# Flamingo block: cross-attention with a gate, then top-1 expert feed-forward

A Trainium2 kernel in raw Bass, and a series of changes to it. Each change is traced through the code, then its result is given.

The first part runs a software pipeline over groups of token tiles: the tensor engine transposes tokens, scores them against folded keys, attends and computes router logits, while the vector, scalar and GpSimd queues do the norms, masks, softmax and PSUM copies, and the sync queue stores the resulting rows to `rows`. Tokens are then sorted by expert with one-hot matmuls, which leave per-tile index lists and gate values, and the small integer `tables` are copied from a transpose of `tab`. The second part loops over sorted tiles: GpSimd gathers rows and scatters results by indirect DMA, and the tensor engine multiplies by expert weights held as a high and a low float32r part in two alternating slots. After the first expert's, weight pieces pass through `staging` into `w_hi` and `w_lo` while the previous expert's tiles run. Every queue is ordered against the others by counting semaphores whose wait values follow the group, tile or piece number.

## The inputs

The reference program's inputs, by name, type and shape:

~~~text
x: float32 [4, 1024, 256]
ctx_1024: float32 [4, 77, 256]
fside_1xSxS2_0: float32 [1, 1024, 77]
g_xattn: float32 [1]
g_ffn: float32 [1]
L0_xattn_W1: float32 [256, 256]
L0_xattn_b1: float32 [256]
L0_xattn_W2: float32 [256, 256]
L0_xattn_b2: float32 [256]
L0_ffn_router_w: float32 [256, 8]
L0_ffn_router_b: float32 [8]
L0_ffn_w1: float32 [8, 256, 2048]
L0_ffn_w2: float32 [8, 1024, 256]
~~~

## The kernel

This version passes the check below. Parts that the changes do not touch are left out, as marked.

~~~python
from contextlib import ExitStack
import concourse.bass as bass
from concourse import mybir
FP32 = mybir.dt.float32
FP32R = mybir.dt.float32r
I32 = mybir.dt.int32
ALU = mybir.AluOpType
ACT = mybir.ActivationFunctionType
AX = mybir.AxisListType
P = 128
def flamingo_block(nc, x, ctx_kv, mask, g_xattn, g_ffn, w1, b1, w2, b2, router_w, router_b, e_w1, e_w2, out):
    B, S, D = x.shape
    KEYS = ctx_kv.shape[1]
    E, _, F2 = e_w1.shape
    F = F2 // 2
    DC = D // P
    NG = S // P
    N = B * S
    NT = N // P
    KB = B * KEYS
    EPS = 1e-5
    SCALE = float(D) ** -0.5
    ROW = D + 2
    MIN_TILES = 3
    PIECES = 3
    PW = F2
    EW = PIECES * PW
    MAXT = NT + MIN_TILES * (E - 1)
    COLS = MAXT + 2
    HALF = 512
    HC = HALF // P
    HOT = 8
    RES = 4
    XR = 4
    assert DC == 2 and F == 2 * HALF and (F // P) * D == PW and D * F2 == DC * P * PW
    x_groups = x.rearrange("b (s p) d -> s p b d", p=P)
    mask_groups = mask.rearrange("a (s p) k -> p (a s) k", p=P)
    out_rows = out.rearrange("b s d -> (b s) d")
    rows = nc.dram_tensor("residual_rows", (N, ROW), FP32).ap()
    rows_groups = rows.rearrange("(b s p) c -> s p b c", b=B, p=P)
    e_w1_pieces = e_w1.rearrange("e (k p) n -> (e k) p n", p=P)
    e_w2_pieces = e_w2.rearrange("e (c p) n -> e p c n", p=P)
    with ExitStack() as top:
        def buffers(stack, make):
            return lambda name, shape, dt=FP32: stack.enter_context(make(name, shape, dt))
        sb = buffers(top, nc.sbuf_tensor)
        def sem(name):
            return top.enter_context(nc.semaphore(name))
        w_hi = sb("w_hi", [P, 2 * EW], FP32R)
        w_lo = sb("w_lo", [P, 2 * EW], FP32R)
        staging = sb("staging", [P, PIECES * PW])
        ident = sb("ident", [P, P])
        col_of_tile = sb("col_of_tile", [P, COLS])
        tanh_g = sb("tanh_g", [P, 2])
        idx_gather = sb("idx_gather", [P, COLS], I32)
        idx_scatter = sb("idx_scatter", [P, COLS], I32)
        gate_sorted = sb("gate_sorted", [P, COLS])
        tables = sb("tables", [4, P], I32)
        tile_expert, tile_first, tile_piece, last_sorted = (tables[r:r + 1, :] for r in range(4))
        part1 = ExitStack()
        sb1 = buffers(part1, nc.sbuf_tensor)
# ... lines 62 to 234 left out
        NB = NT // HOT
        W_CHUNK = PW // 2
        N_CHUNK = PIECES * PW // W_CHUNK
        block = top.enter_context(nc.Block())
        @block.sync
        def _(sp):
            sp.dma_start(ctx_in[:], ctx_kv.rearrange("b k d -> k b d")).then_inc(proj_loaded, 16)
            sp.dma_start(w1_in[:], w1.rearrange("(c p) d -> p c d", p=P)).then_inc(proj_loaded, 16)
            sp.dma_start(w2_in[:], w2.rearrange("(c p) d -> p c d", p=P)).then_inc(proj_loaded, 16)
            with nc.allow_non_contiguous_dma(reason="small vectors"):
                sp.dma_start(b1_in[:], b1.rearrange("(c p) -> p c", p=P)).then_inc(proj_loaded, 16)
                sp.dma_start(b2_in[:], b2.rearrange("(c p) -> p c", p=P)).then_inc(proj_loaded, 16)
            sp.dma_start(x_in[:, 0], x_groups[0]).then_inc(x_loaded[0], 16)
            sp.dma_start(gates_in[:, 0:1], g_xattn.partition_broadcast(P)).then_inc(misc_loaded, 16)
            sp.dma_start(gates_in[:, 1:2], g_ffn.partition_broadcast(P)).then_inc(misc_loaded, 16)
            sp.dma_start(mask_in[:], mask_groups).then_inc(misc_loaded, 16)
            sp.dma_start(router_in[:], router_w.rearrange("(c p) e -> p c e", p=P)).then_inc(misc_loaded, 16)
            sp.dma_start(router_b_all[:], router_b.partition_broadcast(P)).then_inc(misc_loaded, 16)
            for g in range(1, XR):
                sp.dma_start(x_in[:, g], x_groups[g]).then_inc(x_loaded[g], 16)
            for k in range(DC):
                if k:
                    sp.wait_ge(piece_loaded, 16 * k)
                sp.dma_start(staging[:, k * PW:(k + 1) * PW], e_w1_pieces[k]).then_inc(piece_loaded, 16)
            sp.wait_ge(piece_loaded, 16 * DC)
            sp.dma_start(staging[:, DC * PW:EW].rearrange("p (c n) -> p c n", n=D), e_w2_pieces[0]).then_inc(piece_loaded, 16)
            for g in range(NG):
                if g + XR < NG:
                    sp.wait_ge(x1_ready, 2 * (g + 1))
                    sp.dma_start(x_in[:, g % XR], x_groups[g + XR]).then_inc(x_loaded[g % XR], 16)
                sp.wait_ge(rstd2_ready, g + 1)
                sp.dma_start(rows_groups[g], x_row[:, g % 2]).then_inc(rows_stored[g % 2], 16)
            for p in range(PIECES, E * PIECES):
                e, k = divmod(p, PIECES)
                sp.wait_ge(w_ready, p + 1 - PIECES)
                sp.wait_ge(piece_loaded, 16 * p)
                at = staging[:, k * PW:(k + 1) * PW]
                if k < DC:
                    sp.dma_start(at, e_w1_pieces[e * DC + k]).then_inc(piece_loaded, 16)
                else:
                    sp.dma_start(at.rearrange("p (c n) -> p c n", n=D), e_w2_pieces[e]).then_inc(piece_loaded, 16)
        @block.gpsimd
        def _(pool):
            step = [0]
            def link(instruction):
                step[0] += 1
                instruction.then_inc(pool_step, 1)
                pool.wait_ge(pool_step, step[0])
            link(nc.gpsimd.memset(ident[:], 0.0))
            nc.gpsimd.affine_select(out=ident[:], in_=ident[:], compare_op=ALU.not_equal, fill=1.0, base=0,
                                    pattern=[[-1, P]], channel_multiplier=1).then_inc(consts_ready, 1)
            nc.gpsimd.memset(mean_of[:], 1.0 / D)
            nc.gpsimd.memset(minus_half[:], -0.5).then_inc(consts_ready, 1)
            def norm1(g):
                r = g % 2
                pool.wait_ge(mv1_ready, g + 1)
                if g >= 2:
                    pool.wait_ge(masked_ready, g - 1)
                link(nc.gpsimd.tensor_scalar(var_eps[:, 0, r], mv1[:, r, :, 1], EPS, None, ALU.add))
                nc.gpsimd.tensor_tensor(out=rstd1[:, r], in0=var_eps[:, 0, r], in1=minus_half[:],
                                        op=ALU.pow).then_inc(rstd1_ready, 1)
            def mask1(g):
                if g == 0:
                    pool.wait_ge(misc_loaded, 80)
                    pool.wait_ge(bias_ready, 1)
                if g >= 2:
                    pool.wait_ge(masked_ready, g - 1)
                nc.gpsimd.tensor_tensor(out=mask_c[:, g % 2], in0=bias_c[:].rearrange("p (b k) -> p b k", b=B),
                                        in1=mask_in[:, g:g + 1, :].to_broadcast([P, B, KEYS]),
                                        op=ALU.add).then_inc(mask_c_ready, 1)
            def norm2(g):
                r = g % 2
                pool.wait_ge(mv2_ready, g + 1)
                link(nc.gpsimd.tensor_scalar(var_eps[:, 1, r], mv2[:, r, :, 1], EPS, None, ALU.add))
                link(nc.gpsimd.tensor_tensor(out=rstd2[:, g], in0=var_eps[:, 1, r], in1=minus_half[:], op=ALU.pow))
                nc.gpsimd.tensor_copy(x_row[:, r, :, D + 1], rstd2[:, g])
                nc.gpsimd.tensor_tensor(out=x_row[:, r, :, D], in0=mv2[:, r, :, 0], in1=rstd2[:, g],
                                        op=ALU.mult).then_inc(rstd2_ready, 1)
            def low0(c):
                pool.wait_ge(w_hi_ready, c + 1)
                at = slice(c * W_CHUNK, (c + 1) * W_CHUNK)
                lo = nc.gpsimd.tensor_tensor(out=w_lo[:, at], in0=staging[:, at], in1=w_hi[:, at].bitcast(FP32),
                                             op=ALU.subtract)
                if c % 2:
                    lo.then_inc(w_ready, 1)
            norm1(0)
            mask1(0)
            for i in range(1, NG + 2):
                if i < NG:
                    norm1(i)
                    mask1(i)
                if 0 <= i - 2 < NG:
                    norm2(i - 2)
                if 0 <= i - 2 < N_CHUNK:
                    low0(i - 2)
            rstep = [0]
            def rlink(instruction):
                rstep[0] += 1
                instruction.then_inc(route_pool, 1)
                pool.wait_ge(route_pool, rstep[0])
            rlink(nc.gpsimd.memset(before[:], 1.0))
            nc.gpsimd.affine_select(out=before[:], in_=before[:], compare_op=ALU.is_gt, fill=0.0, base=0,
                                    pattern=[[1, P]], channel_multiplier=-1)
            nc.gpsimd.memset(ones[:], 1.0)
            nc.gpsimd.memset(ones_wide[:], 1.0)
            nc.gpsimd.iota(part_iota[:], [[0, 1]], base=0, channel_multiplier=1, allow_small_or_imprecise_dtypes=True)
            nc.gpsimd.iota(slot_iota[:], [[1, P]], base=0, channel_multiplier=0, allow_small_or_imprecise_dtypes=True)
            nc.gpsimd.iota(expert_m8[:], [[1, E]], base=-E, channel_multiplier=0, allow_small_or_imprecise_dtypes=True)
            nc.gpsimd.iota(token_mN[:].rearrange("p (g b) -> p g b", b=B), [[P, NG], [S, B]], base=-N,
                           channel_multiplier=1, allow_small_or_imprecise_dtypes=True)
            nc.gpsimd.iota(col_of_tile[:], [[1, COLS]], base=0, channel_multiplier=0,
                           allow_small_or_imprecise_dtypes=True).then_inc(consts_ready, 1)
            pool.wait_ge(pos_ready, 1)
            pool.wait_ge(consts_ready, 3)
            for t in range((NB - 1) * HOT, NT):
                last = nc.gpsimd.tensor_scalar(slot_hot[:, t], slot_iota[:], pos_f[:, 1, t:t + 1], None, ALU.is_equal)
            last.then_inc(pool_slot_hot, 1)
            pool.wait_ge(lists_ready, 2)
            pool.wait_ge(tables_ready, 1)
            for i in range(2):
                pool.wait_ge(rows_stored[i], 16 * (NG // 2))
            last_tile = pool.value_load(last_sorted[:, 0:1], min_val=E * MIN_TILES - 1, max_val=MAXT - 1)
            total = pool.snap(last_tile + 1)
            def last_row(t):
                return N - 1 if isinstance(t, int) else pool.snap((t >> 6) + (N - 1))
            def gather(t, now):
                nc.gpsimd.tensor_copy(idx_now[:, 0:1], idx_gather[:, bass.ds(t, 1)]).then_inc(idx_now_ready, 1)
                pool.wait_ge(idx_now_ready, now + 1)
                pool.indirect_dma_start(x_sorted[:], None, rows, bass.IndirectOffsetOnAxis(ap=idx_now[:, 0:1], axis=0),
                                        bounds_check=last_row(t), oob_is_err=False).then_inc(gathered, 16)
            def scatter(t, now):
                pool.wait_ge(out_ready, t + 2)
                nc.gpsimd.tensor_copy(idx_now[:, 1:2], idx_scatter[:, bass.ds(t, 1)]).then_inc(idx_now_ready, 1)
                pool.wait_ge(idx_now_ready, now + 1)
                pool.indirect_dma_start(out_rows, bass.IndirectOffsetOnAxis(ap=idx_now[:, 1:2], axis=0), out_tile[:],
                                        None, bounds_check=last_row(t), oob_is_err=False).then_inc(scattered, 16)
            def low_part(t):
                piece = pool.value_load(tile_piece[:, bass.ds(t, 1)], min_val=0, max_val=E * PIECES - 1)
                with pool.If(piece > 0):
                    src = pool.snap((piece % PIECES) * PW)
                    dst = pool.snap(((piece // PIECES) & 1) * EW + src)
                    pool.wait_ge(w_hi_ready, piece + (N_CHUNK - PIECES + 1))
                    nc.gpsimd.tensor_tensor(out=w_lo[:, bass.ds(dst, PW)], in0=staging[:, bass.ds(src, PW)],
                                            in1=w_hi[:, bass.ds(dst, PW)].bitcast(FP32), op=ALU.subtract).then_inc(w_ready, 1)
            for t in range(3):
                if t:
                    pool.wait_ge(xnorm_ready, t)
                    pool.wait_ge(res_ready, t)
                gather(t, t)
            low_part(0)
            with pool.Fori(1, total) as t:
                pool.wait_ge(xnorm_ready, t + 2)
                pool.wait_ge(res_ready, t + 2)
                gather(t + 2, t * 2 + 1)
                scatter(t - 1, t * 2 + 2)
                low_part(t)
            scatter(last_tile, total * 2 + 1)
            pool.wait_ge(gathered, total * 16 + 32)
            pool.wait_ge(scattered, total * 16)
        @block.scalar
        def _(act):
            act.wait_ge(misc_loaded, 80)
            nc.scalar.activation(tanh_g[:], gates_in[:], ACT.Tanh).then_inc(tanh_ready, 1)
            act.wait_ge(prep_pe, 1)
            nc.scalar.copy(w2_t[:], ps_q[0][:].rearrange("p (c d) -> p c d", c=DC)).then_inc(prep_sb, 1)
            act.wait_ge(prep_pe, 2)
            nc.scalar.copy(ctx_t[:, 0], ps_x[0][:, 0:KB]).then_inc(prep_sb, 1)
            act.wait_ge(prep_pe, 4)
            nc.scalar.copy(m_t[:], ps_p[:].rearrange("p (c d) -> p c d", c=DC)).then_inc(mt_ready, 1)
            act.wait_ge(prep_pe, 6)
            act.wait_ge(prep_dve, 4)
            nc.scalar.activation(kp_t[:, 0], ps_q[0][:, 0:KB], ACT.Identity, bias=bq[:, 0:1]).then_inc(prep_sb, 1)
            act.wait_ge(prep_pe, 8)
            nc.scalar.mul(keys_t[:, 0], ps_x[0][:, 0:KB], SCALE).then_inc(prep_sb, 1)
            def high0(c):
                if c % 2 == 0:
                    act.wait_ge(piece_loaded, 16 * (c // 2 + 1))
                at = slice(c * W_CHUNK, (c + 1) * W_CHUNK)
                nc.scalar.copy(w_hi[:, at], staging[:, at]).then_inc(w_hi_ready, 1)
            def copy_xt(g):
                act.wait_ge(xt1_psum, g + 1)
                if g:
                    act.wait_ge(scores_psum, g)
                for k in range(DC):
                    last = nc.scalar.copy(x_t[:, k], ps_q[k][:])
                last.then_inc(xt1_ready, 1)
            def copy_pt(g):
                act.wait_ge(pt_psum, g + 1)
                if g:
                    act.wait_ge(attn_psum, 2 * g)
                nc.scalar.copy(probs_t[:], ps_p[0:KEYS, :]).then_inc(pt_ready, 1)
            def copy_x1t(g):
                act.wait_ge(x1t_psum, g + 1)
                if g:
                    act.wait_ge(logits_psum, g)
                for k in range(DC):
                    last = nc.scalar.copy(x1_t[:, k], ps_x[k][:])
                last.then_inc(x1t_ready, 1)
            def softmax(g):
                r = g % 2
                act.wait_ge(max_ready, g + 1)
                if g >= 2:
                    act.wait_ge(pt_psum, g - 1)
                    act.wait_ge(inv_ready, g - 1)
                for b in range(B):
                    last = nc.scalar.activation(probs[:, r, b], masked[:, b], ACT.Exp, bias=neg_max[:, r, b:b + 1],
                                                accum_out=prob_sum[:, r, b:b + 1])
                last.then_inc(probs_ready, 1)
            copy_xt(0)
            for i in range(1, NG + 3):
                if i < NG:
                    copy_xt(i)
                if 0 <= i - 2 < NG:
                    copy_pt(i - 2)
                if 0 <= i - 3 < NG:
                    copy_x1t(i - 3)
                if i - 1 < NG:
                    softmax(i - 1)
                if i - 1 < N_CHUNK:
                    high0(i - 1)
            act.wait_ge(centered, 1)
            nc.scalar.activation(work_b[:], work_b[:], ACT.Exp).then_inc(gate_exp, 1)
            act.wait_ge(pos_ready, 1)
            act.wait_ge(consts_ready, 3)
            for n in range(1, NB - 1):
                for t in range(n * HOT, (n + 1) * HOT):
                    last = nc.scalar.activation(slot_hot[:, t], slot_iota[:], ACT.Abs, bias=pos_f[:, 1, t:t + 1], scale=-1.0)
# ... lines 462 to 465 left out
            act.wait_ge(tab_psum, 1)
            nc.scalar.copy(tables[:], ps_l[0:4, 0:P]).then_inc(tables_ready, 1)
            act.wait_ge(tables_ready, 1)
            last_tile = act.value_load(last_sorted[:, 0:1], min_val=E * MIN_TILES - 1, max_val=MAXT - 1)
            total = act.snap(last_tile + 1)
            def x_high(t):
                act.wait_ge(xt_psum, t + 1)
                nc.scalar.copy(xt_hi[:], px[:, 0:D].rearrange("p (k n) -> p k n", k=DC)).then_inc(xhi_ready, 1)
            def residual_copy(t):
                act.wait_ge(gathered, t * 16 + 16)
                act.wait_ge(gathered, t * 16 + 16)
                nc.scalar.copy(residual[:, bass.ds((t & (RES - 1)) * D, D)], x_sorted[:, 0:D]).then_inc(res_ready, 1)
            def gate_half(t, j, start):
                act.wait_ge(up_psum[j], t + 1)
                if not start:
                    act.wait_ge(hidden_ready[j], t)
                nc.scalar.activation(silu[:, j], pa[j][:], ACT.Silu).then_inc(silu_ready[j], 1)
            def h_high(t, j, start):
                act.wait_ge(ht_psum[j], t + 1)
                if not start:
                    act.wait_ge(down_psum[j], t + j)
                nc.scalar.copy(ht_hi[:, j], ph[j][:]).then_inc(hhi_ready[j], 1)
            residual_copy(0)
            x_high(0)
            def tile(t, start):
                gate_half(t, 0, start)
                residual_copy(t + 1)
                act.wait_ge(up_psum[1], t + 1)
                x_high(t + 1)
                gate_half(t, 1, start)
                piece = act.value_load(tile_piece[:, bass.ds(t, 1)], min_val=0, max_val=E * PIECES - 1)
                first = act.value_load(tile_first[:, bass.ds(t, 1)], min_val=0, max_val=MAXT)
                h_high(t, 0, start)
                with act.If(piece > 0):
                    slot = ((piece // PIECES) & 1) * EW
                    src = (piece % PIECES) * PW
                    act.wait_ge(down_psum[1], first + 1)
                    act.wait_ge(piece_loaded, (piece + 1) * 16)
                    act.wait_ge(piece_loaded, (piece + 1) * 16)
                    nc.scalar.copy(w_hi[:, bass.ds(slot + src, PW)], staging[:, bass.ds(src, PW)]).then_inc(w_hi_ready, 1)
                h_high(t, 1, start)
            tile(0, True)
            with act.Fori(1, total) as t:
                tile(t, False)
        @block.vector
        def _(dve):
            dve.wait_ge(proj_loaded, 80)
            nc.vector.tensor_reduce(w1_mean[:, 0], w1_in[:], AX.X, ALU.add).then_inc(prep_dve, 1)
            dve.wait_ge(prep_dve, 1)
            nc.vector.tensor_scalar(w1_mean[:, 1], w1_mean[:, 0], 1.0 / D, None, ALU.mult).then_inc(prep_dve, 1)
            dve.wait_ge(prep_dve, 2)
            nc.vector.tensor_tensor(out=w1_c[:], in0=w1_in[:], in1=w1_mean[:, 1].unsqueeze(2).to_broadcast([P, DC, D]),
                                    op=ALU.subtract).then_inc(prep_dve, 1)
            dve.wait_ge(prep_pe, 2)
            nc.vector.tensor_copy(ctx_t[:, 1], ps_x[1][:, 0:KB]).then_inc(prep_sb, 1)
            dve.wait_ge(tanh_ready, 1)
            nc.vector.tensor_scalar(values[:], ctx_in[:], tanh_g[0:KEYS, 0:1], None, ALU.mult)
            dve.wait_ge(prep_pe, 3)
            nc.vector.tensor_tensor(out=router_c[:], in0=router_in[:],
                                    in1=ps_o[:, 1, 0:E].unsqueeze(1).to_broadcast([P, DC, E]), op=ALU.subtract)
            dve.wait_ge(prep_pe, 4)
            nc.vector.tensor_tensor(out=bq[:], in0=ps_l[:, 0:DC], in1=b2_in[:], op=ALU.add).then_inc(prep_dve, 1)
            dve.wait_ge(prep_dve, 4)
            nc.vector.tensor_copy(bq_wide[:], bq[:].unsqueeze(2).to_broadcast([P, DC, P])).then_inc(prep_dve, 1)
# ... lines 530 to 533 left out
            def last_of_preparation():
                dve.wait_ge(prep_pe, 7)
                nc.vector.tensor_scalar(bias_c[:], ps_o[:].rearrange("p a d -> p (a d)")[:, 0:KB], SCALE, None,
                                        ALU.mult).then_inc(bias_ready, 1)
                dve.wait_ge(prep_pe, 8)
                nc.vector.tensor_scalar(keys_t[:, 1], ps_x[1][:, 0:KB], SCALE, None, ALU.mult).then_inc(prep_sb, 1)
            def stats1(g):
                r = g % 2
                dve.wait_ge(x_loaded[g % XR], 16 * (g // XR + 1))
                for b in range(B):
                    last = nc.vector.bn_stats(bn1[:, r, b], x_in[:, g % XR, b])
                last.then_inc(bn1_ready, 1)
                dve.wait_ge(bn1_ready, g + 1)
                if g >= 2:
                    dve.wait_ge(rstd1_ready, g - 1)
                for b in range(B):
                    last = nc.vector.bn_aggr(mv1[:, r, b], bn1[:, r, b])
                last.then_inc(mv1_ready, 1)
# ... lines 552 to 565 left out
            def invert_sums(g):
                r = g % 2
                dve.wait_ge(probs_ready, g + 1)
                nc.vector.reciprocal(prob_inv[:, r], prob_sum[:, r]).then_inc(inv_ready, 1)
                dve.wait_ge(inv_ready, g + 1)
            def add_attention(g, half):
                r = g % 2
                dve.wait_ge(attn_psum, 2 * g + half + 1)
                if half == 0 and g >= 2:
                    dve.wait_ge(rows_stored[r], 16 * (g // 2))
                    dve.wait_ge(x1t_psum, g - 1)
                for b in range(2 * half, 2 * half + 2):
                    last = nc.vector.scalar_tensor_tensor(out=x_row[:, r, b, 0:D], in0=ps_o[:, b % 2],
                                                          scalar=prob_inv[:, r, b:b + 1], in1=x_in[:, g % XR, b],
                                                          op0=ALU.mult, op1=ALU.add)
                last.then_inc(x1_ready, 1)
            def stats2(g):
                r = g % 2
                dve.wait_ge(x1_ready, 2 * (g + 1))
                for b in range(B):
                    last = nc.vector.bn_stats(bn2[:, r, b], x_row[:, r, b, 0:D])
                last.then_inc(bn2_ready, 1)
                dve.wait_ge(bn2_ready, g + 1)
                if g >= 2:
                    dve.wait_ge(rstd2_ready, g - 1)
                for b in range(B):
                    last = nc.vector.bn_aggr(mv2[:, r, b], bn2[:, r, b])
                last.then_inc(mv2_ready, 1)
            def keep_logits(g):
                dve.wait_ge(logits_psum, g + 1)
                nc.vector.tensor_copy(logits[:, g * B:(g + 1) * B], ps_l[:, 0:B * E].rearrange("p (b e) -> p b e", b=B)
                                      ).then_inc(logits_ready, 1)
# ... lines 598 to 613 left out
            def link(instruction):
                step[0] += 1
                instruction.then_inc(route_step, 1)
                dve.wait_ge(route_step, step[0])
            def over_experts(v):
                return v.unsqueeze(2).to_broadcast([P, NT, E])
            def over_tiles(v):
                return v.unsqueeze(1).to_broadcast([P, NT, E])
# ... lines 622 to 626 left out
            link(nc.vector.tensor_reduce(best[:], logits[:], AX.X, ALU.max))
            nc.vector.tensor_tensor(out=work_b[:], in0=logits[:], in1=over_experts(best[:]), op=ALU.subtract).then_inc(centered, 1)
            link(nc.vector.tensor_tensor(out=work_a[:], in0=logits[:], in1=over_experts(best[:]), op=ALU.is_equal))
            dve.wait_ge(consts_ready, 3)
            link(nc.vector.tensor_tensor(out=work_a[:], in0=work_a[:], in1=over_tiles(expert_m8[:]), op=ALU.mult))
            link(nc.vector.tensor_reduce(first[:], work_a[:], AX.X, ALU.min))
            nc.vector.tensor_tensor(out=onehot[:].rearrange("p e t -> p t e"), in0=over_tiles(expert_m8[:]),
                                    in1=over_experts(first[:]), op=ALU.is_equal).then_inc(onehot_ready, 1)
            dve.wait_ge(gate_exp, 1)
            link(nc.vector.tensor_reduce(best[:], work_b[:], AX.X, ALU.add))
# ... lines 637 to 690 left out
            dve.wait_ge(lists_step, 1)
            nc.vector.tensor_scalar(idx_gather[:], ps_s[:, 0:COLS], float(N), float(N - 1), ALU.add, ALU.min).then_inc(lists_ready, 1)
            nc.vector.tensor_scalar(idx_scatter[:], ps_s[:, 0:COLS], float(N), None, ALU.add)
            nc.vector.tensor_copy(gate_sorted[:], ps_s[:, COLS:2 * COLS]).then_inc(lists_ready, 1)
            dve.wait_ge(lists_ready, 2)
            dve.wait_ge(tables_ready, 1)
            last_tile = dve.value_load(last_sorted[:, 0:1], min_val=E * MIN_TILES - 1, max_val=MAXT - 1)
            total = dve.snap(last_tile + 1)
            def norm(t):
                dve.wait_ge(gathered, t * 16 + 16)
                if not (isinstance(t, int) and t == 0):
                    dve.wait_ge(xt_psum, t)
                nc.vector.tensor_scalar(x_norm[:], x_sorted[:, 0:D], x_sorted[:, D + 1:D + 2], x_sorted[:, D:D + 1],
                                        ALU.mult, ALU.subtract).then_inc(xnorm_ready, 1)
            def x_low(t):
                dve.wait_ge(xhi_ready, t + 1)
                nc.vector.tensor_tensor(out=xt_lo[:], in0=px[:, 0:D].rearrange("p (k n) -> p k n", k=DC),
                                        in1=xt_hi[:].bitcast(FP32), op=ALU.subtract).then_inc(xlo_ready, 1)
            def multiply(t, j, start):
                dve.wait_ge(silu_ready[j], t + 1)
                if not start:
                    dve.wait_ge(ht_psum[j], t)
                nc.vector.tensor_tensor(out=hidden[:, j], in0=pg[j][:], in1=silu[:, j], op=ALU.mult
                                        ).then_inc(hidden_ready[j], 1)
            def h_low(t, j):
                dve.wait_ge(hhi_ready[j], t + 1)
                nc.vector.tensor_tensor(out=ht_lo[:, j], in0=ph[j][:], in1=ht_hi[:, j].bitcast(FP32),
                                        op=ALU.subtract).then_inc(hlo_ready[j], 1)
            def finish(t):
                if not (isinstance(t, int) and t == 0):
                    dve.wait_ge(scattered, t * 16)
                dve.wait_ge(down_psum[1], t + 2)
                nc.vector.scalar_tensor_tensor(out=out_tile[:], in0=py[:, 0:D], scalar=gate_sorted[:, bass.ds(t, 1)],
                                               in1=residual[:, bass.ds((t & (RES - 1)) * D, D)], op0=ALU.mult,
                                               op1=ALU.add).then_inc(out_ready, 1)
            def tile(t, start):
                multiply(t, 0, start)
                norm(t + 1)
                x_low(t + 1)
                multiply(t, 1, start)
                h_low(t, 0)
                if not start:
                    finish(t - 1)
                h_low(t, 1)
            dve.sem_inc(out_ready, 1)
            norm(0)
            x_low(0)
            tile(0, True)
            tile(1, False)
            with dve.Fori(2, total) as t:
                tile(t, False)
            finish(last_tile)
        @block.tensor
        def _(pe):
            mm = nc.tensor.matmul
            pe.wait_ge(proj_loaded, 80)
            pe.wait_ge(consts_ready, 1)
            for k in range(DC):
                for oc in range(DC):
                    last = nc.tensor.transpose(ps_q[0][:, k * D + oc * P:k * D + (oc + 1) * P],
                                               w2_in[:, oc, k * P:(k + 1) * P], ident[:])
            last.then_inc(prep_pe, 1)
            for dc in range(DC):
                for b in range(B):
                    last = nc.tensor.transpose(ps_x[dc][:, b * KEYS:(b + 1) * KEYS], ctx_in[:, b, dc * P:(dc + 1) * P],
                                               ident[0:KEYS, 0:KEYS])
            last.then_inc(prep_pe, 1)
            pe.wait_ge(misc_loaded, 80)
            pe.wait_ge(consts_ready, 2)
            for k in range(DC):
                last = mm(ps_o[:, 1, 0:E], mean_of[:], router_in[:, k], start=k == 0, stop=k == DC - 1)
            last.then_inc(prep_pe, 1)
            pe.wait_ge(prep_sb, 3)
            for oc in range(DC):
                for k in range(DC):
                    mm(ps_l[:, oc:oc + 1], w2_t[:, k, oc * P:(oc + 1) * P], b1_in[:, k:k + 1], start=k == 0,
                       stop=k == DC - 1)
            for dc in range(DC):
                for k in range(DC):
                    last = mm(ps_p[:, dc * D:(dc + 1) * D], w1_in[:, k, dc * P:(dc + 1) * P], w2_t[:, k], start=k == 0,
                              stop=k == DC - 1)
            last.then_inc(prep_pe, 1)
            pe.wait_ge(prep_dve, 3)
            for oc in range(DC):
                for k in range(DC):
                    last = mm(ps_s[:, oc * D:(oc + 1) * D], w2_t[:, k, oc * P:(oc + 1) * P], w1_c[:, k], start=k == 0,
                              stop=k == DC - 1)
            last.then_inc(prep_pe, 1)
            pe.wait_ge(mt_ready, 1)
            for oc in range(DC):
                for k in range(DC):
                    last = mm(ps_q[oc][:, 0:KB], m_t[:, k, oc * P:(oc + 1) * P], ctx_t[:, k], start=k == 0, stop=k == DC - 1)
            last.then_inc(prep_pe, 1)
            pe.wait_ge(prep_sb, 6)
            pe.wait_ge(prep_dve, 5)
            for k in range(DC):
                last = mm(ps_o[:].rearrange("p a d -> p (a d)")[:, 0:KB], bq_wide[:, k], kp_t[:, k], start=k == 0,
                          stop=k == DC - 1)
            last.then_inc(prep_pe, 1)
            for dc in range(DC):
                for k in range(DC):
                    last = mm(ps_x[dc][:, 0:KB], m_c[:, k, dc * P:(dc + 1) * P], kp_t[:, k], start=k == 0, stop=k == DC - 1)
            last.then_inc(prep_pe, 1)
            def transpose_tokens(g):
                pe.wait_ge(x_loaded[g % XR], 16 * (g // XR + 1))
                if g:
                    pe.wait_ge(xt1_ready, g)
                for k in range(DC):
                    for b in range(B):
                        last = nc.tensor.transpose(ps_q[k][:, b * P:(b + 1) * P], x_in[:, g % XR, b, k * P:(k + 1) * P],
                                                   ident[:])
                last.then_inc(xt1_psum, 1)
            def transpose_probs(g):
                pe.wait_ge(probs_ready, g + 1)
                if g:
                    pe.wait_ge(pt_ready, g)
                for b in range(B):
                    last = nc.tensor.transpose(ps_p[0:KEYS, b * P:(b + 1) * P], probs[:, g % 2, b], ident[:])
                last.then_inc(pt_psum, 1)
            def transpose_x1(g):
                pe.wait_ge(x1_ready, 2 * (g + 1))
                if g:
                    pe.wait_ge(x1t_ready, g)
                for k in range(DC):
                    for b in range(B):
                        last = nc.tensor.transpose(ps_x[k][:, b * P:(b + 1) * P], x_row[:, g % 2, b, k * P:(k + 1) * P],
                                                   ident[:])
                last.then_inc(x1t_psum, 1)
            def scores(g):
                pe.wait_ge(xt1_ready, g + 1)
                if g:
                    pe.wait_ge(masked_ready, g)
                for b in range(B):
                    for k in range(DC):
                        last = mm(ps_s[:, b * KEYS:(b + 1) * KEYS], x_t[:, k, b * P:(b + 1) * P],
                                  keys_t[:, k, b * KEYS:(b + 1) * KEYS], start=k == 0, stop=k == DC - 1)
                last.then_inc(scores_psum, 1)
            def attend(g, half):
                if half == 0:
                    pe.wait_ge(pt_ready, g + 1)
                if g or half:
                    pe.wait_ge(x1_ready, 2 * g + half)
                for b in range(2 * half, 2 * half + 2):
                    last = mm(ps_o[:, b % 2], probs_t[:, b * P:(b + 1) * P], values[:, b], start=True, stop=True)
                last.then_inc(attn_psum, 1)
            def route_logits(g):
                pe.wait_ge(x1t_ready, g + 1)
                if g:
                    pe.wait_ge(logits_ready, g)
                for b in range(B):
                    for k in range(DC):
                        last = mm(ps_l[:, b * E:(b + 1) * E], x1_t[:, k, b * P:(b + 1) * P], router_c[:, k],
                                  start=k == 0, stop=k == DC - 1)
                last.then_inc(logits_psum, 1)
            transpose_tokens(0)
            pe.wait_ge(prep_sb, 8)
            for i in range(1, NG + 3):
                if i < NG:
                    transpose_tokens(i)
                if i - 1 < NG:
                    scores(i - 1)
                if 0 <= i - 2 < NG:
                    transpose_probs(i - 2)
                if 0 <= i - 3 < NG:
                    transpose_x1(i - 3)
                if 0 <= i - 2 < NG:
                    attend(i - 2, 0)
                if 0 <= i - 3 < NG:
                    route_logits(i - 3)
                if 0 <= i - 2 < NG:
                    attend(i - 2, 1)
            pe.wait_ge(onehot_ready, 1)
            pe.wait_ge(consts_ready, 3)
            hot = onehot[:].rearrange("p e t -> p (e t)")
            mm(ps_q[0][:, 0:E * NT], before[:], hot, start=True, stop=True)
            mm(ps_q[1][:, 0:E * NT], ones[:], hot, start=True, stop=True).then_inc(ranks_psum, 1)
            pe.wait_ge(tab_ready, 1)
            nc.tensor.transpose(ps_l[0:4, 0:P], tab[:], ident[:]).then_inc(tab_psum, 1)
            for n in range(NB):
                if 0 < n < NB - 1:
                    pe.wait_ge(act_slot_hot, n)
# ... lines 872 to 874 left out
                for t in range(n * HOT, (n + 1) * HOT):
                    last = mm(ps_s[:, 0:2 * COLS], slot_hot[:, t], tile_hot[:, t].rearrange("p v c -> p (v c)"),
                              start=t == 0, stop=t == NT - 1)
            last.then_inc(lists_step, 1)
            pe.wait_ge(lists_ready, 2)
            pe.wait_ge(tables_ready, 1)
            last_tile = pe.value_load(last_sorted[:, 0:1], min_val=E * MIN_TILES - 1, max_val=MAXT - 1)
            total = pe.snap(last_tile + 1)
            def transpose_x(t):
                pe.wait_ge(xnorm_ready, t + 1)
                for k in range(DC):
                    last = nc.tensor.transpose(px[:, k * P:(k + 1) * P], x_norm[:, k * P:(k + 1) * P], ident[:])
                last.then_inc(xt_psum, 1)
            def up(t, j, slot):
                if j == 0:
                    pe.wait_ge(xlo_ready, t + 1)
                n = 0
                for k in range(DC):
                    for xt, ws in ((xt_hi, (w_hi, w_lo)), (xt_lo, (w_hi,))):
                        for w in ws:
                            for ps, col in ((pa[j], j * HALF), (pg[j], F + j * HALF)):
                                last = mm(ps[:], xt[:, k], w[:, bass.ds(slot + (k * PW + col), HALF)], start=n == 0,
                                          stop=n == 3 * DC - 1)
                            n += 1
                last.then_inc(up_psum[j], 1)
            def transpose_h(t, j, start=False):
                pe.wait_ge(hidden_ready[j], t + 1)
                if j == 0 and not start:
                    pe.wait_ge(hlo_ready[0], t)
                for c in range(HC):
                    last = nc.tensor.transpose(ph[j][:, c * P:(c + 1) * P], hidden[:, j, c * P:(c + 1) * P], ident[:])
                last.then_inc(ht_psum[j], 1)
            def down(t, j, slot):
                n = 0
                for c in range(HC):
                    for ht, ws in ((ht_hi, (w_hi, w_lo)), (ht_lo, (w_hi,))):
                        for w in ws:
                            last = mm(py[:, 0:D], ht[:, j, c * P:(c + 1) * P],
                                      w[:, bass.ds(slot + (DC * PW + (j * HC + c) * D), D)],
                                      start=j == 0 and n == 0, stop=j == 1 and n == 3 * HC - 1)
                            n += 1
                last.then_inc(down_psum[j], 1)
            pe.sem_inc(down_psum[1], 1)
            transpose_x(0)
            pe.wait_ge(w_ready, PIECES)
            up(0, 0, 0)
            up(0, 1, 0)
# ... lines 922 to 927 left out
            with pe.Fori(1, total) as t:
                now = pe.snap(expert_now)
                old = pe.snap(expert_old)
                pe.wait_ge(w_ready, now * PIECES + DC)
                up(t, 0, (now & 1) * EW)
                transpose_h(t - 1, 1)
# ... lines 934 to 937 left out
                pe.wait_ge(out_ready, t)
                pe.wait_ge(w_ready, old * PIECES + PIECES)
                down(t - 1, 0, (old & 1) * EW)
                pe.wait_ge(hlo_ready[1], t)
# ... lines 942 to 945 left out
            transpose_h(last_tile, 1)
            pe.wait_ge(hlo_ready[0], last_tile + 1)
            pe.wait_ge(out_ready, last_tile + 1)
            pe.wait_ge(w_ready, old * PIECES + PIECES)
            down(last_tile, 0, (old & 1) * EW)
            pe.wait_ge(hlo_ready[1], last_tile + 1)
            down(last_tile, 1, (old & 1) * EW)
_INS = ['x', 'ctx_1024', 'fside_1xSxS2_0', 'g_xattn', 'g_ffn', 'L0_xattn_W1', 'L0_xattn_b1', 'L0_xattn_W2',
        'L0_xattn_b2', 'L0_ffn_router_w', 'L0_ffn_router_b', 'L0_ffn_w1', 'L0_ffn_w2']
def kernel(**inputs):
# ... lines 956 to 960 left out
    for name in _INS:
        a = np.ascontiguousarray(inputs[name])
        arrays[f"in_{name}"] = a
        args.append(nc.dram_tensor(f"in_{name}", a.shape, mybir.dt.from_np(a.dtype), kind="ExternalInput").ap())
    x = inputs["x"]
    args.append(nc.dram_tensor("out_0", x.shape, mybir.dt.from_np(np.dtype("float32")), kind="ExternalOutput").ap())
# ... lines 967 to 970 left out
~~~

## The check

Each version is built for the chip and then run in the instruction-level simulator with its race detector on. The run must end, and the outputs must be finite and agree with the reference within bounds. A version can fail by a data race (a PSUM bank conflict among them), a semaphore race, a deadlock, NaN or inf, wrong values, a read of memory that it has not written, or a refusal by the build. The simulator fills memory that was never written with NaN and refuses most reads of bytes that still belong to an earlier tile.

## Change 1, to the kernel above

~~~diff
--- before.py
+++ after.py
@@ -26,7 +26,7 @@
     PW = F2
     EW = PIECES * PW
     MAXT = NT + MIN_TILES * (E - 1)
-    COLS = MAXT + 2
+    COLS = MAXT + 1
     HALF = 512
     HC = HALF // P
     HOT = 8
@@ -368,28 +368,16 @@
                 pool.wait_ge(idx_now_ready, now + 1)
                 pool.indirect_dma_start(out_rows, bass.IndirectOffsetOnAxis(ap=idx_now[:, 1:2], axis=0), out_tile[:],
                                         None, bounds_check=last_row(t), oob_is_err=False).then_inc(scattered, 16)
-            def low_part(t):
-                piece = pool.value_load(tile_piece[:, bass.ds(t, 1)], min_val=0, max_val=E * PIECES - 1)
-                with pool.If(piece > 0):
-                    src = pool.snap((piece % PIECES) * PW)
-                    dst = pool.snap(((piece // PIECES) & 1) * EW + src)
-                    pool.wait_ge(w_hi_ready, piece + (N_CHUNK - PIECES + 1))
-                    nc.gpsimd.tensor_tensor(out=w_lo[:, bass.ds(dst, PW)], in0=staging[:, bass.ds(src, PW)],
-                                            in1=w_hi[:, bass.ds(dst, PW)].bitcast(FP32), op=ALU.subtract).then_inc(w_ready, 1)
-            for t in range(3):
-                if t:
-                    pool.wait_ge(xnorm_ready, t)
-                    pool.wait_ge(res_ready, t)
-                gather(t, t)
-            low_part(0)
+            gather(0, 0)
+            pool.wait_ge(xnorm_ready, 1)
+            pool.wait_ge(res_ready, 1)
+            gather(1, 1)
             with pool.Fori(1, total) as t:
-                pool.wait_ge(xnorm_ready, t + 2)
-                pool.wait_ge(res_ready, t + 2)
-                gather(t + 2, t * 2 + 1)
-                scatter(t - 1, t * 2 + 2)
-                low_part(t)
-            scatter(last_tile, total * 2 + 1)
-            pool.wait_ge(gathered, total * 16 + 32)
+                pool.wait_ge(xnorm_ready, t + 1)
+                pool.wait_ge(res_ready, t + 1)
+                gather(t + 1, t * 2)
+                scatter(t - 1, t * 2 + 1)
+            scatter(last_tile, total * 2)
             pool.wait_ge(scattered, total * 16)
         @block.scalar
         def _(act):
@@ -440,10 +428,9 @@
                     last = nc.scalar.activation(probs[:, r, b], masked[:, b], ACT.Exp, bias=neg_max[:, r, b:b + 1],
                                                 accum_out=prob_sum[:, r, b:b + 1])
                 last.then_inc(probs_ready, 1)
-            copy_xt(0)
             for i in range(1, NG + 3):
-                if i < NG:
-                    copy_xt(i)
+                if i - 1 < NG:
+                    copy_xt(i - 1)
                 if 0 <= i - 2 < NG:
                     copy_pt(i - 2)
                 if 0 <= i - 3 < NG:
@@ -731,6 +718,14 @@
                 h_low(t, 0)
                 if not start:
                     finish(t - 1)
+                piece = dve.value_load(tile_piece[:, bass.ds(t, 1)], min_val=0, max_val=E * PIECES - 1)
+                with dve.If(piece > 0):
+                    slot = ((piece // PIECES) & 1) * EW
+                    src = (piece % PIECES) * PW
+                    dve.wait_ge(w_hi_ready, piece + (N_CHUNK - PIECES + 1))
+                    nc.vector.tensor_tensor(out=w_lo[:, bass.ds(slot + src, PW)], in0=staging[:, bass.ds(src, PW)],
+                                            in1=w_hi[:, bass.ds(slot + src, PW)].bitcast(FP32),
+                                            op=ALU.subtract).then_inc(w_ready, 1)
                 h_low(t, 1)
             dve.sem_inc(out_ready, 1)
             norm(0)
@@ -842,17 +837,16 @@
                         last = mm(ps_l[:, b * E:(b + 1) * E], x1_t[:, k, b * P:(b + 1) * P], router_c[:, k],
                                   start=k == 0, stop=k == DC - 1)
                 last.then_inc(logits_psum, 1)
-            transpose_tokens(0)
             pe.wait_ge(prep_sb, 8)
             for i in range(1, NG + 3):
-                if i < NG:
-                    transpose_tokens(i)
                 if i - 1 < NG:
-                    scores(i - 1)
+                    transpose_tokens(i - 1)
                 if 0 <= i - 2 < NG:
                     transpose_probs(i - 2)
                 if 0 <= i - 3 < NG:
                     transpose_x1(i - 3)
+                if i - 1 < NG:
+                    scores(i - 1)
                 if 0 <= i - 2 < NG:
                     attend(i - 2, 0)
                 if 0 <= i - 3 < NG:
~~~

The change cuts `COLS` and the gather look-ahead by one, moves the `w_lo` subtraction from `low_part` to the vector engine, and starts each group's token transposes and copies one iteration later. Two things are to be checked: whether the vector queue's wait on `w_hi_ready` depends only on work that can finish before it, and whether the `gather` columns and `idx_now_ready` counts fit the shorter look-ahead.

Ahead of `dve.wait_ge(w_hi_ready, piece + (N_CHUNK - PIECES + 1))`, which is `piece + 4`, two calls in the same tile carry the waits that matter. `h_low(t, 0)` needs `hhi_ready[0]` of `t + 1`, so the scalar queue has done `h_high(t, 0, start)` and reaches its own `If`. `finish(t - 1)` needs `down_psum[1]` of `t + 1`, which covers `first + 1` up to a `first` of `t` (a larger one would already deadlock the kernel above, where `h_high(t, 1, start)` stands behind the same wait); for tile 0, `pe.sem_inc(down_psum[1], 1)` supplies the 1. `piece_loaded` needs the sync queue's `w_ready` of `piece - 2`, counted by the subtraction three pieces earlier. Nothing queued after the vector wait is needed.

`gather(0, 0)` and `gather(1, 1)` make two index copies; trip `t` uses `t * 2` and `t * 2 + 1`, the last scatter `total * 2`, so each wait of `now + 1` equals the copies made. The top column, `last_tile + 1`, is at most `MAXT`, inside `COLS = MAXT + 1`.

`transpose_tokens(i - 1)` and `copy_xt(i - 1)` share iteration `i` with `scores(i - 1)`; `softmax(i - 2)` and `attend(i - 3, 1)`, which feed the two other transposes, stand one iteration earlier.

Verdict: it passes the check.

Result: the version passed the check.

## Change 2, to the kernel above

This one passes the check and is taken as given; a later change starts from it.

~~~diff
--- before.py
+++ after.py
@@ -318,11 +318,11 @@
                 if c % 2:
                     lo.then_inc(w_ready, 1)
             norm1(0)
-            mask1(0)
             for i in range(1, NG + 2):
+                if i - 1 < NG:
+                    mask1(i - 1)
                 if i < NG:
                     norm1(i)
-                    mask1(i)
                 if 0 <= i - 2 < NG:
                     norm2(i - 2)
                 if 0 <= i - 2 < N_CHUNK:
@@ -440,10 +440,9 @@
                     last = nc.scalar.activation(probs[:, r, b], masked[:, b], ACT.Exp, bias=neg_max[:, r, b:b + 1],
                                                 accum_out=prob_sum[:, r, b:b + 1])
                 last.then_inc(probs_ready, 1)
-            copy_xt(0)
             for i in range(1, NG + 3):
-                if i < NG:
-                    copy_xt(i)
+                if i - 1 < NG:
+                    copy_xt(i - 1)
                 if 0 <= i - 2 < NG:
                     copy_pt(i - 2)
                 if 0 <= i - 3 < NG:
@@ -842,17 +841,16 @@
                         last = mm(ps_l[:, b * E:(b + 1) * E], x1_t[:, k, b * P:(b + 1) * P], router_c[:, k],
                                   start=k == 0, stop=k == DC - 1)
                 last.then_inc(logits_psum, 1)
-            transpose_tokens(0)
             pe.wait_ge(prep_sb, 8)
             for i in range(1, NG + 3):
-                if i < NG:
-                    transpose_tokens(i)
                 if i - 1 < NG:
-                    scores(i - 1)
+                    transpose_tokens(i - 1)
                 if 0 <= i - 2 < NG:
                     transpose_probs(i - 2)
                 if 0 <= i - 3 < NG:
                     transpose_x1(i - 3)
+                if i - 1 < NG:
+                    scores(i - 1)
                 if 0 <= i - 2 < NG:
                     attend(i - 2, 0)
                 if 0 <= i - 3 < NG:
~~~

## Change 3, on top of change 1

This one passes the check and is taken as given; a later change starts from it.

~~~diff
--- before.py
+++ after.py
@@ -26,7 +26,7 @@
     PW = F2
     EW = PIECES * PW
     MAXT = NT + MIN_TILES * (E - 1)
-    COLS = MAXT + 1
+    COLS = MAXT + 2
     HALF = 512
     HC = HALF // P
     HOT = 8
@@ -318,11 +318,11 @@
                 if c % 2:
                     lo.then_inc(w_ready, 1)
             norm1(0)
-            mask1(0)
             for i in range(1, NG + 2):
+                if i - 1 < NG:
+                    mask1(i - 1)
                 if i < NG:
                     norm1(i)
-                    mask1(i)
                 if 0 <= i - 2 < NG:
                     norm2(i - 2)
                 if 0 <= i - 2 < N_CHUNK:
@@ -480,12 +480,12 @@
                 act.wait_ge(up_psum[1], t + 1)
                 x_high(t + 1)
                 gate_half(t, 1, start)
+                h_high(t, 0, start)
                 piece = act.value_load(tile_piece[:, bass.ds(t, 1)], min_val=0, max_val=E * PIECES - 1)
-                first = act.value_load(tile_first[:, bass.ds(t, 1)], min_val=0, max_val=MAXT)
-                h_high(t, 0, start)
                 with act.If(piece > 0):
                     slot = ((piece // PIECES) & 1) * EW
                     src = (piece % PIECES) * PW
+                    first = act.value_load(tile_first[:, bass.ds(t, 1)], min_val=0, max_val=MAXT)
                     act.wait_ge(down_psum[1], first + 1)
                     act.wait_ge(piece_loaded, (piece + 1) * 16)
                     act.wait_ge(piece_loaded, (piece + 1) * 16)
~~~

## Change 4, on top of change 2

~~~diff
--- before.py
+++ after.py
@@ -318,11 +318,11 @@
                 if c % 2:
                     lo.then_inc(w_ready, 1)
             norm1(0)
+            mask1(0)
             for i in range(1, NG + 2):
-                if i - 1 < NG:
-                    mask1(i - 1)
                 if i < NG:
                     norm1(i)
+                    mask1(i)
                 if 0 <= i - 2 < NG:
                     norm2(i - 2)
                 if 0 <= i - 2 < N_CHUNK:
~~~

The change puts `mask1(0)` back before the GpSimd loop and `mask1(i)` back after `norm1(i)`, keeping the later `transpose_tokens`, `copy_xt` and `scores`. Two things are to be checked: whether `transpose_probs` and `transpose_x1` can have their waits met before `scores(i - 1)` is issued, and whether `mask1(i)` can obtain `masked_ready` without needing any GpSimd instruction queued behind it.

`transpose_probs(i - 2)` waits for `probs_ready` of `i - 1`, counted by `softmax(i - 2)` in scalar iteration `i - 1`. `transpose_x1(i - 3)` waits for `x1_ready` of `2 * (i - 2)`, counted after `attend(i - 3, 1)` in tensor iteration `i - 1`. Both stand ahead of `scores(i - 1)` in the version it starts from, and the diff alters only the GpSimd queue. Written out, that queue changes in one respect: for `g >= 2`, `mask1(g)` now precedes `norm2(g - 2)` and `low0(g - 2)`. These transposes can be blocked only if that step adds a wait.

For `g >= 2` both `norm1(g)` and `mask1(g)` wait for `masked_ready` of `g - 1`, and `mask1(g)` now follows `norm1(g)` directly. In front of `norm1(g)` stand the same instructions as before, through `low0(g - 3)` and `mask1(g - 1)`. Once `norm1(g)` has passed, `mask1(g)` passes as well, so `norm2(g - 2)` is held by nothing new. The same count still guards the reuse of `mask_c[:, g % 2]`. Group 0's waits keep their place between `norm1(0)` and `norm1(1)`.

Verdict: it passes the check.

Result: the version passed the check.

## Change 5, on top of change 3

~~~diff
--- before.py
+++ after.py
@@ -26,7 +26,7 @@
     PW = F2
     EW = PIECES * PW
     MAXT = NT + MIN_TILES * (E - 1)
-    COLS = MAXT + 2
+    COLS = MAXT + 1
     HALF = 512
     HC = HALF // P
     HOT = 8
@@ -480,8 +480,9 @@
                 act.wait_ge(up_psum[1], t + 1)
                 x_high(t + 1)
                 gate_half(t, 1, start)
+                piece = act.value_load(tile_piece[:, bass.ds(t, 1)], min_val=0, max_val=E * PIECES - 1)
+                first = act.value_load(tile_first[:, bass.ds(t, 1)], min_val=0, max_val=MAXT)
                 h_high(t, 0, start)
-                piece = act.value_load(tile_piece[:, bass.ds(t, 1)], min_val=0, max_val=E * PIECES - 1)
                 with act.If(piece > 0):
                     slot = ((piece // PIECES) & 1) * EW
                     src = (piece % PIECES) * PW
~~~

The change sets `COLS` to `MAXT + 1` and loads `piece` and `first` before `h_high(t, 0, start)`, with the load of `first` inside the `If` kept. Two things are to be checked: whether the highest column that `gather` and `scatter` name lies inside `idx_gather` and `idx_scatter`, and whether the `down_psum[1]` wait uses tile `t`'s `first` with both loads present.

`last_tile` is loaded with `max_val=MAXT - 1`, and `pool.Fori(1, total)` ends at `t = last_tile`. The call `gather(t + 1, t * 2)` therefore names column `last_tile + 1`, at most `MAXT`. The scatters reach `last_tile`, at most `MAXT - 1`. With `COLS = MAXT + 1` the columns run from 0 to `MAXT`, and the vector queue fills all of `idx_gather[:]` and `idx_scatter[:]` from `ps_s[:, 0:COLS]` before `lists_ready` reaches 2. The top column exists, it is written, and the `ALU.min` with `float(N - 1)` keeps its row number within `rows`.

On the scalar queue both loads of `first` read `tile_first[:, bass.ds(t, 1)]`, a row of `tables` filled by the copy that counts `tables_ready`, which the queue has waited for. The line inside the `If` binds the name last, directly ahead of `act.wait_ge(down_psum[1], first + 1)`. `t` is the same at both loads, so the repeated load yields the same number. `piece` crosses `h_high(t, 0, start)` as it does in the kernel above, and `h_high` takes only `t`, the half and `start`.

Verdict: it passes the check.

Result: the version passed the check.
